# A change to a kernel

A Trainium2 kernel in raw Bass for eight cores. Each change is traced through the code before it is run; then its result is given, and at the end why.

## The inputs

From the reference program:

~~~python
kernel_name = 'mk_conv_attn_hybrid_d4_conv_nchw256_r4_e91ed0'
~~~

The reference program's inputs, by name, type and shape, before any split over the cores:

~~~text
x: float32 [4, 64, 32, 32]
L0_conv_ln1_w: float32 [2, 64]
L0_conv_ln1_b: float32 [2, 64]
L0_conv_in_proj_w: float32 [2, 256, 64]
L0_conv_conv_w: float32 [2, 128, 1, 3, 3]
L0_conv_conv_b: float32 [2, 128]
L0_conv_x_proj_w: float32 [2, 4, 36, 128]
L0_conv_dt_proj_w: float32 [2, 4, 128, 4]
L0_conv_dt_proj_b: float32 [2, 4, 128]
L0_conv_A_log: float32 [2, 512, 16]
L0_conv_Ds: float32 [2, 512]
L0_conv_out_norm_w: float32 [2, 128]
L0_conv_out_norm_b: float32 [2, 128]
L0_conv_out_proj_w: float32 [2, 64, 128]
L1_conv_w_reduce: float32 [16, 64]
L1_conv_b_reduce: float32 [16]
L1_conv_w_span: float32 [144, 16]
L1_conv_b_span: float32 [144]
L2_attn_Wh: float32 [64, 16]
L2_attn_bh: float32 [16]
L2_attn_Wl: float32 [64, 16]
L2_attn_bl: float32 [16]
L2_attn_Wg: float32 [64, 64]
L2_attn_bg: float32 [64]
L2_ffn_Wr: float32 [64, 8]
L2_ffn_br: float32 [8]
L2_ffn_ln_g: float32 [8, 64]
L2_ffn_ln_b: float32 [8, 64]
L2_ffn_W1: float32 [8, 64, 256]
L2_ffn_b1: float32 [8, 256]
L2_ffn_W2: float32 [8, 256, 64]
L2_ffn_b2: float32 [8, 64]
L3_attn_Wq: float32 [64, 32]
L3_attn_Wv: float32 [64, 32]
L3_attn_Vw: float32 [32]
L3_ffn_gate_w: float32 [16, 64]
L3_ffn_lattice_weights: float32 [16, 64, 64]
L3_ffn_out_w: float32 [64, 64]
L3_ffn_out_b: float32 [64]
L3_ffn_ln_g: float32 [64]
L3_ffn_ln_b: float32 [64]
~~~

## The kernel

This version passes the check below. Parts that the changes do not touch are left out, as marked.

~~~python
from contextlib import ExitStack
import concourse.bass as bass
from concourse import mybir
F32 = mybir.dt.float32
BF16 = mybir.dt.bfloat16
F32R = mybir.dt.float32r
ACT = mybir.ActivationFunctionType
ALU = mybir.AluOpType
AX = mybir.AxisListType
CORES, B, C, HW = 8, 4, 64, 32
SHARERS = CORES // B
L = HW * HW
HALF = L // 2
RUN = 4
MINE = HALF // SHARERS
PADW = HW + 2
LAYERS, DI, NS, KD, R = 2, 128, 16, 4, 4
DH = DI // 2
MS = NS // 2
PAIRS = KD * MS
UNITS = 2 * PAIRS
# ... lines 22 to 28 stand in the diff
QB = 2 * MINE // 128
E2, H2, TOP2 = 8, 256, 2
UN = 32
E3, TOP3 = 16, 6
PAIR_STEPS = 8
# ... lines 34 to 39 stand in the diff
    t, j = divmod(pair, PAIRS)
    return t * PAIRS + j // 2 * 2 + dh + 1
def nth_pair(pair):
    t, j = divmod(pair, PAIRS)
# ... lines 44 to 47 left out
def columns(spec):
    at, out = 0, {}
    for name, rows, cols, row0 in spec:
        out[name] = (at, rows, cols, row0)
# ... lines 52 to 59 stand in the diff
SHARED, SHARED_COLS = columns([
    ("same_center", C, 128, 0), ("mean_upper", 128, 128, 0), ("mean128", 128, 128, 0), ("eps6", 128, 1, 0), ("eps5", 128, 1, 0),
    ("center128", 128, 128, 0), ("fold", 128, DH, 0),
    ("ident", 128, 128, 0), ("center2", 128, 128, 0), ("mean2", 128, 128, 0),
    ("group", 128, 128, 0), ("causal", 128, 128 * SHARERS, 0), ("unmix", 128, 128, 0), ("mine", 128, SHARERS, 0),
    ("restart", 128, TB * E2 + QB * E3, 0),
    ("reduce", 128, 128, 0), ("b_reduce", 1, 128, 0), ("span", 128, TAPS * 128, 0),
    ("b_span", 128, TAPS, 0),
    ("Wh", 128, 2 * 128, 0), ("Wl", 128, 2 * 128, 0), ("Wg", 128, 2 * C, 0), ("bh", 128, 1, 0),
    ("bl", 128, 1, 0), ("bg", 128, C, 0),
    ("Wr", 128, 2 * E2, 0), ("br", 128, E2, 0), ("ln_g", 128, E2, 0), ("ln_b", 128, E2, 0),
    ("W1", 128, E2 * H2, 0), ("b1", 128, 2 * E2, 0), ("W2", 128, 2 * E2 * C, 0), ("b2", E2, C, 96),
    ("Wq", 128, 2 * 128, 0), ("Wv", 128, 2 * 128, 0), ("Vw", 128, PAIR_STEPS * 32, 0),
# ... lines 73 to 78 stand in the diff
        self.sem, self.per = sem, per
    def at(self, turn=0, j=None):
        return turn * self.per + (self.per if j is None else j)
def program(nc, x, entry_w, layer_w, shared_w, pick_w, select_w, out):
    ctx = ExitStack()
    with ctx:
# ... lines 85 to 88 left out
        def flag(name, per=1):
            return Flag(ctx.enter_context(nc.semaphore(name)), per)
        EW = [sb(f"entry_weights_{i}", [128, ENTRY_COLS]) for i in range(LAYERS)]
# ... lines 92 to 94 left out
        pick_bc = sb("pick_bc", [128, 2 * MS, 128], F32R)
# ... lines 96 to 98 left out
        def lw(layer, name, a=0, n=None):
            at, rows, cols, row0 = (ENTRY if name in ENTRY else LAYER)[name]
            table = (EW if name in ENTRY else LW)[layer]
            return table[row0:row0 + rows, at + a:at + (cols if n is None else a + n)]
        def sw(name, a=0, n=None):
            at, rows, cols, row0 = SHARED[name]
            return SW[row0:row0 + rows, at + a:at + (cols if n is None else a + n)]
        xs = sb("xs", [C, L])
        X = sb("X", [128, HALF])
        padded = sb("padded", [DI, PADW, PADW])
        zgate = sb("zgate", [DI, L])
        conv_sum = ysum = sb("ysum", [DI, L])
# ... lines 111 to 119 left out
        pick_in = delta[:, 0:2, :].rearrange("p a b -> p (a b)")
# ... lines 121 to 124 left out
        zeros = sb("zeros", [128, DH])
        in_bias = sb("in_bias", [DI, LAYERS, 2])
# ... lines 127 to 136 left out
        halves = [slice(h * HALF, (h + 1) * HALF) for h in range(2)]
        pool_sum = drive[:, 1, :]
# ... lines 139 to 141 left out
        next_sq, next_rs = b_all[:, 0, :], b_all[:, 1, :]
# ... lines 143 to 152 left out
        b1g = sb("b1g", [128, 2 * E2])
# ... lines 154 to 165 left out
        col = sb("col", [128, 8, TB])
# ... lines 167 to 173 left out
        P_y, P_b, P_c, P_m = pb("P_y"), pb("P_b"), pb("P_c"), pb("P_m")
        hid = parts[:, 0, 0:HALF]
        span_parts = pick_bc[:].rearrange("p a b -> p (a b)")[:, 0:TAPS * 128]
        ones = ysum[0:1, 0:HALF]
# ... lines 178 to 185 left out
        def turned_part(b, q):
            at = b * 128 + q * DH
            return turned_drive[:, :, at:at + DH].rearrange("p h (r c) -> p h r c", c=HW)
        def du_block(b):
            rows = 128 // HW
            return du_turned[:, b * rows:(b + 1) * rows].rearrange("p (h r) c -> p h r c", h=2)
        def image(ap):
            return ap.rearrange("p (a b) -> p a b", b=HW)
        def turned(ap):
# ... lines 195 to 202 stand in the diff
            return SHARERS * (128 * k + 16 * (PAIR_STEPS - s))
        def take_query(copy, a):
            rows = slice(32 * a, 32 * a + 32)
            return copy(query4[rows], P_m[rows, 0:2 * MINE].rearrange("p (g a) -> p a g", a=4)[:, a, :])
# ... lines 207 to 213 stand in the diff
        rate_exp, rate_out, last_half = map(flag, ("rate_exp", "rate_out", "last_half"))
        skip_sum = flag("skip_sum", 2)
        in_folded, prep_mm, prep_out = ([flag(f"{n}_{t}") for t in range(LAYERS)] for n in (
            "in_folded", "prep_mm", "prep_out"))
        ln_cen, ln_sq, ln_var, ln_rs, ln_out = (flag("ln_" + n, m) for n, m in (
# ... lines 219 to 222 left out
        act_tap, pool_tap = flag("act_tap", 2 * ACT_TAPS), flag("pool_tap", 2 * (ACT_TAPS - 1))
        conv_mm, u_ready, col_ready = flag("conv_mm", 2), flag("u_ready", 2), flag("col_ready")
        pick_out = flag("pick_out")
# ... lines 226 to 255 left out
        on_cen, on_sq, on_var, on_rs, on_out = (flag("on_" + n, m) for n, m in (
# ... lines 257 to 267 left out
        fold_mm, folded, x_one, x_two = (flag(n) for n in ("fold_mm", "folded", "x_one", "x_two"))
        weights_ready = flag("weights_ready", 5)
        SPAN_ONE, SPAN_TWO, SCALED, W1_ONE, W1_TWO = range(1, 6)
        group_mm, group_act, group_dve = flag("group_mm", 3), flag("group_act", 5), flag("group_dve", 5)
        MEAN, VAR, HID_MM = range(1, 4)
        TAKEN, SQUARED, LOGGED, ROOTED, HID_ONE = range(1, 6)
        NEGATED, FRAMED, _, FRAMED_ALL, HID_OUT = range(1, 6)
        tap_mm, tap_out, tap_pair, tap_sum = (flag(n, m) for n, m in (
            ("tap_mm", TAPS), ("tap_out", TAPS), ("tap_pair", TAP_PAIRS), ("tap_sum", TAPS - TAP_PAIRS)))
        inv_out = flag("inv_out", 2)
        lh_mm, lh_out, lh_two, g_mm, g_out = (flag(n, m) for n, m in (
# ... lines 279 to 301 left out
        pair_tanh, pair_mm = (flag(n, PAIR_STEPS * QB) for n in ("pair_tanh", "pair_mm"))
        sc_dve = flag("sc_dve", 5 * QB)
        sc_exp, sc_tr, sc_T, sc_av = (flag(n, QB) for n in ("sc_exp", "sc_tr", "sc_T", "sc_av"))
# ... lines 305 to 308 left out
        weight_banks = [P[:, c:c + 2 * MINE] for c in (0, HALF) for P in (P_b, P_c)]
        block = ctx.enter_context(nc.Block())
        @block.sync
# ... lines 312 to 318 stand in the diff
            sp.dma_start(LW[1][:], layer_w[1]).then_inc(layer_in[1].sem, 16)
            sp.dma_start(pick[:], select_w).then_inc(late_in.sem, 16)
            sp.dma_start(SW[:, SCAN_COLS:], shared_w[:, SCAN_COLS:]).then_inc(late_in.sem, 16)
            lower, upper = slice(0, DH), slice(DH, DI)
            for t in range(LAYERS):
                def store_rows(c):
                    sp.wait_ge(bc_copied.sem, bc_copied.at(t, c + 1))
                    sp.dma_start(bc_store[t, c], bc_rows[:]).then_inc(bc_written.sem, 16)
                def load_rows(i):
                    load, j = t * LOADS + i, i - 1 if i % 2 else i + 1
                    kk, m = divmod(j, MS)
                    if i % 16 == 0:
                        sp.wait_ge(bc_written.sem, bc_written.at(t, 16 * (i // 16 + 1)))
                    if load >= 3:
                        sp.wait_ge(*used(load - 3))
                    for q, rows in enumerate((lower, upper)):
                        row = bc_store[t, kk // 2, 2 * NS * (i % 2) + NS * (kk % 2) + q * MS + m, :]
                        sp.dma_start(slots[load % 3][rows], row.unsqueeze(0).broadcast_to([DH, L])).then_inc(
                            slot_in[load % 3].sem, 16)
                def spread_steps(kk):
                    g, i = t * KD + kk, kk % 2
                    sp.wait_ge(delta_out.sem, delta_out.at(t, kk + 2))
                    if g >= 2:
                        sp.wait_ge(exp_out.sem, (g - 1) * 2 * MS)
                    for rows in (lower, upper):
                        sp.dma_start(step_low[rows, i, :], delta[lower, kk, :]).then_inc(low_step.sem, 16)
# ... lines 345 to 351 left out
                def upper_steps(kk):
                    sp.wait_ge(*spread(t, kk, 0))
                    sp.dma_start(step_high[lower, kk, :], delta[upper, kk, :]).then_inc(high_step.sem, 16)
                def upper_du(kk):
                    sp.wait_ge(*spread(t, kk, 0, of_du=True))
                    sp.wait_ge(du_mm.sem, du_mm.at(t, kk + 2))
                    sp.dma_start(du_high[lower, kk % 2, :], du_high[upper, kk % 2, :]).then_inc(high_du.sem, 16)
# ... lines 359 to 372 left out
            sp.wait_ge(y_ready.sem, y_ready.at())
            sp.dma_start(out, result[:]).then_inc(stored.sem, 16)
            sp.wait_ge(stored.sem, 16)
        @block.gpsimd
# ... lines 377 to 382 stand in the diff
                        pool.wait_ge(act_tap.sem, act_tap.at(t, h * ACT_TAPS + i + 1))
                        if i > 1:
                            pool.wait_ge(pool_tap.sem, pool_tap.at(t, h * (ACT_TAPS - 1) + i - 1))
                        nc.gpsimd.tensor_tensor(pool_sum[:, part], scaled_taps[h * ACT_TAPS] if i == 1 else pool_sum[:, part],
                                                scaled_taps[h * ACT_TAPS + i], ALU.add).then_inc(pool_tap.sem, 1)
                def delta_u(kk):
                    g = t * KD + kk
# ... lines 390 to 392 left out
                    nc.gpsimd.tensor_tensor(du_high[:, kk % 2, :], delta[:, kk, :], (u_row if kk < 2 else u_col)[:],
                                            ALU.mult).then_inc(du_pool.sem, 1)
                def drives(j):
# ... lines 396 to 398 left out
                    for dh in range(2):
# ... lines 400 to 404 left out
                        nc.gpsimd.tensor_tensor(drives_of[dh], (du_high if dh else du_low)[:, kk % 2, :],
                                                slots[load % 3], ALU.mult).then_inc(drive_out.sem, 1)
# ... lines 407 to 442 left out
                for j in TURNED:
                    kk, m = divmod(j, MS)
                    if m == MS // 2 and kk + 1 < KD:
# ... lines 446 to 449 left out
            pool.wait_ge(scaled.sem, scaled.at(LAYERS - 1))
            nc.gpsimd.memset(framed[:, HROWS + 1, :], 0.0).then_inc(cleared.sem, 1)
            pool.wait_ge(on_cen.sem, on_cen.at(LAYERS - 1))
# ... lines 453 to 458 stand in the diff
                rows = slice(32 * g, 32 * g + 32)
                last = nc.gpsimd.tensor_tensor(span_parts[rows], sw("span")[rows], span_parts[rows], ALU.subtract)
            last.then_inc(weights_ready.sem, 1)
            for i in range(TAP_PAIRS):
                pool.wait_ge(tap_out.sem, 2 * i + 2)
# ... lines 464 to 469 stand in the diff
            last.then_inc(weights_ready.sem, 1)
            pool.wait_ge(weights_ready.sem, SCALED)
            pool.wait_ge(c_mm.sem, c_mm.at(LAYERS - 1))
            nc.gpsimd.tensor_copy(W1_parts[0], sw("W1")).then_inc(weights_ready.sem, 1)
            pool.wait_ge(weights_ready.sem, W1_ONE)
            pool.wait_ge(s_mm.sem, s_mm.at())
            nc.gpsimd.tensor_tensor(W1_parts[1], sw("W1"), W1_parts[0], ALU.subtract).then_inc(weights_ready.sem, 1)
            pool.wait_ge(tap_out.sem, tap_out.at())
            nc.gpsimd.memset(w_parts, 0.0).then_inc(cleared.sem, 1)
            for h, rows in enumerate(own):
                pool.wait_ge(*((x_two.sem, h) if h else (cleared.sem, WEIGHTS)))
                pool.wait_ge(x_one.sem, h + 1)
                nc.gpsimd.tensor_tensor(x_parts[own[1 - h], h, :], normed2[rows], x_parts[rows, h, :],
# ... lines 483 to 489 stand in the diff
                for h, part in enumerate(pieces):
                    act.wait_ge(cen.sem, cen.at(turn, h + 1))
                    nc.scalar.activation(sq[:, part], P[:, banks[h]], ACT.Square).then_inc(done.sem, 1)
            def inverse_root(var, root, turn, eps, P, rs, pieces, banks):
                for h, part in enumerate(pieces):
                    act.wait_ge(var.sem, var.at(turn, h + 1))
                    nc.scalar.activation(rs[:, part], P[:, banks[h]], ACT.Ln, bias=sw(eps)).then_inc(root.sem, 1)
                    act.wait_ge(root.sem, root.at(turn, 2 * h + 1))
                    nc.scalar.activation(rs[:, part], rs[:, part], ACT.Exp, scale=-0.5).then_inc(root.sem, 1)
            def rates(t):
                act.wait_ge(layer_in[t].sem, layer_in[t].at())
                nc.scalar.activation(A_exp[:, t, :], lw(t, "A_log"), ACT.Exp).then_inc(rate_exp.sem, 1)
# ... lines 502 to 512 stand in the diff
                    act.wait_ge(x_mm.sem, x_mm.at(t, h + 1))
                    r0 = 1 + h * HW // 2
                    nc.scalar.activation(padded[:, r0:r0 + HW // 2, 1:1 + HW], image(P_c[:, part]), ACT.Identity,
                                         bias=in_bias[:, t, 0:1]).then_inc(pad_full.sem, 1)
                for h in range(2):
                    act.wait_ge(pad_full.sem, pad_full.at(t, h + 1))
                    for i in range(ACT_TAPS):
                        dy, dx = divmod(PE_TAPS + i, 3)
                        r0 = dy + h * HW // 2
                        nc.scalar.activation(image(scaled_taps[h * ACT_TAPS + i]),
                                             padded[:, r0:r0 + HW // 2, dx:dx + HW], ACT.Identity,
                                             scale=lw(t, "conv_w", PE_TAPS + i, 1)).then_inc(act_tap.sem, 1)
                act.wait_ge(z_mm.sem, z_mm.at(t))
                nc.scalar.activation(zgate[:], P_m[:], ACT.Silu, bias=in_bias[:, t, 1:2]).then_inc(z_gate.sem, 1)
                if t == 0:
                    act.wait_ge(layer_in[1].sem, layer_in[1].at())
                    for j, name in enumerate(("in_x", "in_z")):
# ... lines 530 to 536 stand in the diff
                    nc.scalar.activation(u_row[:, part], conv_sum[:, part], ACT.Silu,
                                         bias=lw(t, "conv_b")).then_inc(u_ready.sem, 1)
                nc.scalar.preload_act_table_set("softplus")
                def take_step(kk):
                    act.wait_ge(dt_mm.sem, dt_mm.at(t, kk + 2))
                    nc.scalar.activation(delta[:, kk, :], (P_y, P_c)[kk % 2][:], ACT.Identity,
                                         bias=lw(t, "dt_b", ORDER[kk], 1)).then_inc(soft_in.sem, 1)
                if t:
                    act.wait_ge(high_step.sem, high_step.at(t - 1))
                else:
                    act.wait_ge(pick_out.sem, 1)
                for h, part in enumerate(halves):
                    act.wait_ge(dt_mm.sem, dt_mm.at(t, h + 1))
                    nc.scalar.activation(delta[:, 0, part], P_m[:, part], ACT.Softplus,
                                         bias=lw(t, "dt_b", ORDER[0], 1)).then_inc(delta_out.sem, 1)
# ... lines 552 to 664 left out
            def exp_act(b):
                N = pair_keys(BLOCKS[b], 0)
# ... lines 667 to 669 left out
            def turned_act(b):
                N = pair_keys(BLOCKS[b], 0)
# ... lines 672 to 741 left out
            for b, k in enumerate(BLOCKS):
                for s in range(PAIR_STEPS):
# ... lines 744 to 758 left out
                    if g == 2:
                        act.wait_ge(pair_in.sem, V_TOKENS)
                        nc.scalar.copy(u_col[:, 0:HALF], P_c[:, 0:HALF]).then_inc(vt_out.sem, 1)
# ... lines 762 to 769 left out
            for i, rows in enumerate(own):
                for half_rows in own:
                    last = nc.scalar.copy(twice[half_rows, i * MINE:(i + 1) * MINE], normed_mine[rows])
            last.then_inc(dup_out.sem, 1)
            top_exp_act(top_lat, E3)
            top_turn_act(top_lat)
            norm_act(n_last, "eps5")
        @block.vector
# ... lines 778 to 794 stand in the diff
                for h, step in CONV_ORDER:
                    part, tap = halves[h], PE_TAPS + ACT_TAPS + step
                    total = image(conv_sum[:, part])
                    if step:
                        dve.wait_ge(conv_tap.sem, conv_tap.at(t, conv_place(h, step - 1)))
# ... lines 800 to 814 stand in the diff
                            ins = nc.vector.scalar_tensor_tensor(total, shifted, w, total, ALU.mult, ALU.add)
                    ins.then_inc(conv_tap.sem, 1)
                dve.wait_ge(u_ready.sem, u_ready.at(t))
                dve.wait_ge(z_mm.sem, z_mm.at(t))
                nc.vector.tensor_copy(image(u_col[:]), turned(u_row[:])).then_inc(col_ready.sem, 1)
                dve.wait_ge(rate_exp.sem, rate_exp.at(t))
                nc.vector.tensor_scalar(A_neg[:, t, :], A_exp[:, t, :], -1.0, None, ALU.mult).then_inc(rate_out.sem, 1)
                if t:
                    dve.wait_ge(drive_out.sem, drive_out.at(t - 1))
                for h, part in enumerate(halves):
                    dve.wait_ge(delta_out.sem, delta_out.at(t, h + 1))
                    nc.vector.tensor_tensor(du_high[:, 0, part], delta[:, 0, part], u_row[:, part],
                                            ALU.mult).then_inc(du_dve.sem, 1)
# ... lines 828 to 831 left out
                nc.vector.tensor_copy(bc_rows[:], P_b[64:128]).then_inc(bc_copied.sem, 1)
                dve.wait_ge(du_mm.sem, du_mm.at(t, 2))
                nc.vector.tensor_copy(du_turned[:, HW // 2:], image(P_y[:, halves[1]])).then_inc(du_half.sem, 1)
# ... lines 835 to 950 left out
            def max_dve(b):
                base, N, P = 5 * b, pair_keys(BLOCKS[b], 0), (P_y, P_b)[b % 2]
                masked = P[:, N - 128 * SHARERS:N]
                dve.wait_ge(pair_mm.sem, pair_mm.at(0, PAIR_STEPS * (b + 1)))
                nc.vector.tensor_tensor(masked, masked, sw("causal"), ALU.add).then_inc(sc_dve.sem, 1)
                dve.wait_ge(sc_dve.sem, sc_dve.at(0, base + 1))
                nc.vector.tensor_reduce(col[:, 0, b:b + 1], P[:, 0:N], AX.X, ALU.max).then_inc(sc_dve.sem, 1)
                dve.wait_ge(sc_dve.sem, sc_dve.at(0, base + 2))
                nc.vector.tensor_scalar(col[:, 1, b:b + 1], col[:, 0, b:b + 1], -1.0, None, ALU.mult).then_inc(sc_dve.sem, 1)
            def scale_dve(b):
                base = 5 * b
                dve.wait_ge(sc_exp.sem, sc_exp.at(0, b + 1))
                nc.vector.reciprocal(col[:, 3, b:b + 1], col[:, 2, b:b + 1]).then_inc(sc_dve.sem, 1)
# ... lines 964 to 966 left out
                nc.vector.tensor_scalar(unmixed[:, b % 2, :], sw("unmix"), col[:, 3, b:b + 1], None, ALU.mult).then_inc(sc_dve.sem, 1)
            def take_mine(out, src, part):
                runs = lambda ap, r: ap.rearrange("p (g r a) -> p r g a", r=SHARERS, a=RUN)[:, r]
                to = out[:].rearrange("p (g a) -> p g a", a=RUN)
                nc.vector.tensor_scalar(to, runs(src, 0), sw("mine", 0, 1), None, ALU.mult).then_inc(mine.sem, 1)
                dve.wait_ge(mine.sem, part)
                nc.vector.scalar_tensor_tensor(to, runs(src, 1), sw("mine", 1, 1), to, ALU.mult, ALU.add).then_inc(mine.sem, 1)
# ... lines 974 to 980 stand in the diff
                                  (framed[own[1], 0:1, 1:1 + HW], own[0], X[own[0], HALF - HW:])):
                nc.vector.tensor_scalar(to, image(src), col[rows, 1, 0:1], col[rows, 4, 0:1], ALU.add,
                                        ALU.mult).then_inc(group_dve.sem, 1)
            dve.wait_ge(group_dve.sem, FRAMED_ALL)
            dve.wait_ge(group_act.sem, HID_ONE)
            nc.vector.scalar_tensor_tensor(hid[own[1]], P_m[own[1], 0:HALF], 0.0, hid[own[1]], ALU.max,
                                           ALU.subtract).then_inc(group_dve.sem, 1)
            for tap in range(TAPS):
                dy, dx = divmod(tap, 3)
                dve.wait_ge(tap_mm.sem, tap_mm.at(0, tap + 1))
                nc.vector.scalar_tensor_tensor(
                    image(tapped[tap]), image(tap_banks[tap % 4]), sw("b_span", tap, 1),
                    framed[:, dy:dy + HROWS, dx:dx + HW], ALU.add, ALU.mult).then_inc(tap_out.sem, 1)
            dve.wait_ge(tap_sum.sem, tap_sum.at())
            for part in quarters:
                nc.vector.tensor_tensor(X[:, part], X[:, part], P_y[:, part], ALU.add).then_inc(inv_out.sem, 1)
# ... lines 997 to 999 left out
            nc.vector.scalar_tensor_tensor(hk[rows], P_b[rows], sw("bh")[rows], hk[rows], ALU.add,
                                           ALU.subtract).then_inc(lh_two.sem, 1)
            dve.wait_ge(lh_out.sem, 2)
            for i, part in enumerate(halves):
                if i:
                    nc.vector.memset(g_one[:, :, own[1]], 1.0).then_inc(g_out.sem, 1)
                    dve.wait_ge(g_mm.sem, g_mm.at())
                    nc.vector.tensor_tensor(g_one[:, :, own[0]], P_c[:, 0:TB * C].rearrange("p (t c) -> p t c", t=TB),
                                            sw("bg").unsqueeze(1).broadcast_to([128, TB, C]), ALU.add).then_inc(g_out.sem, 1)
                for rows in (slice(32, 64), slice(96, 128)):
                    nc.vector.scalar_tensor_tensor(lq[rows, part], P_m[rows, part], sw("bl")[rows], lq[rows, part],
                                                   ALU.add, ALU.subtract).then_inc(lh_two.sem, 1)
            for n in range(TB):
                dve.wait_ge(s_mm.sem, s_mm.at(0, n + 1))
                nc.vector.tensor_reduce(col[:, 0, n:n + 1], (P_b, P_c)[n % 2][:], AX.X, ALU.max).then_inc(s_max.sem, 1)
                dve.wait_ge(s_max.sem, s_max.at(0, n + 1))
# ... lines 1016 to 1022 stand in the diff
            dve.wait_ge(skip_out.sem, skip_out.at())
            for h, part in enumerate(halves):
                rows = own[h]
                dve.wait_ge(den.sem, den.at(0, 2 * h + 2))
                nc.vector.tensor_tensor(sq[rows, part], P_y[own[0], part], rs[own[0], part],
                                        ALU.mult).then_inc(attn_out.sem, 1)
                dve.wait_ge(attn_out.sem, attn_out.at(0, 2 * h + 1))
                nc.vector.tensor_tensor(X[rows], X[rows], sq[rows, part], ALU.add).then_inc(attn_out.sem, 1)
            norm_dve(n_ffn, normed)
            dve.wait_ge(cleared.sem, WEIGHTS)
# ... lines 1033 to 1035 left out
            for h, part in enumerate(halves):
                dve.wait_ge(top_expert.tr.sem, h + 1)
                nc.vector.tensor_copy(wT[96:96 + E2, part], P_m[96:96 + E2, part]).then_inc(plain_wT.sem, 1)
            for e in range(E2):
                for h, part in enumerate(halves):
# ... lines 1041 to 1044 left out
                    nc.vector.tensor_tensor(
                        gated[e % 2][:, :, part], hidden[:, 2 * (e % 2):2 * (e % 2) + 2, part],
                        P_m[:, part].unsqueeze(1).broadcast_to([128, 2, HALF]), ALU.mult).then_inc(gate_out.sem, 1)
# ... lines 1048 to 1094 left out
            for j in range(E3 // 2):
# ... lines 1096 to 1098 left out
                nc.vector.tensor_tensor(mixed[j // 2 % 2][:, j % 2, 0:2 * MINE], twice, weight_banks[j % 4],
                                        ALU.mult).then_inc(mix_out.sem, 1)
            dve.wait_ge(lat_mm.sem, lat_mm.at())
            for part in n_last.pieces:
                nc.vector.scalar_tensor_tensor(h3[:, part], P_y[:, part], sw("out_b"), normed_mine[:, part], ALU.add,
                                               ALU.add).then_inc(h3_out.sem, 1)
            for h, part in enumerate(n_last.pieces):
                dve.wait_ge(n_last.rs.sem, n_last.rs.at(n_last.turn, 2 * h + 2))
                nc.vector.scalar_tensor_tensor(nrm[:, part], P_m[:, n_last.banks[h]], sw("g3"), rs[:, part], ALU.mult,
                                               ALU.mult).then_inc(last_out.sem, 1)
                dve.wait_ge(last_out.sem, last_out.at(0, h + 1))
                nc.vector.scalar_tensor_tensor(result[:, part], nrm[:, part], sw("b3"), X_mine[:, part], ALU.add,
                                               ALU.add).then_inc(y_ready.sem, 1)
        @block.tensor
        def _(pe):
# ... lines 1114 to 1116 left out
                for part in halves:
                    last = half(out, lhsT, rhs, part, start, stop)
                return last
# ... lines 1120 to 1141 stand in the diff
                if t == 0:
                    prepare(t, P_m)
                keep_warm(2)
                pe.wait_ge(in_folded[t].sem, 1)
# ... lines 1146 to 1152 stand in the diff
                    pe.wait_ge(x_out.sem, t)
                for h in range(2):
                    for tap in range(PE_TAPS):
                        dy, dx = divmod(tap, 3)
                        r0 = dy + h * HW // 2
                        last = nc.tensor.matmul(
                            P_b[:, halves[h]], lw(t, "conv", tap * DI, DI),
                            padded[:, r0:r0 + HW // 2, dx:dx + HW],
                            start=tap == 0, stop=tap == PE_TAPS - 1)
                    last.then_inc(conv_mm.sem, 1)
# ... lines 1163 to 1165 left out
                def project_turned(c, P):
                    for b in range(TB):
                        last = nc.tensor.matmul(P[:, b * 2 * NS:(b + 1) * 2 * NS],
                                                (u_col if c else u_row)[:, b * 128:b * 128 + 128],
                                                lw(t, "xproj", c * 128 + 64, 2 * NS), start=True, stop=True)
                    last.then_inc(b_mm.sem, 1)
                def turn_du(kk, P, blocks):
                    for b in blocks:
                        last = nc.tensor.transpose(P[:, b * 128:b * 128 + 128],
                                                   du_high[:, kk % 2, b * 128:b * 128 + 128], sw("ident"))
                    last.then_inc(du_mm.sem, 1)
                def turn_drive(pair, dh):
                    for b in range(TB):
                        last = nc.tensor.transpose((P_m, P_b)[dh][:, b * 128:b * 128 + 128],
# ... lines 1180 to 1187 stand in the diff
                    half(P_m, W_dt[:, t, ORDER[0] * DI:(ORDER[0] + 1) * DI], u_row[:], part).then_inc(dt_mm.sem, 1)
# ... lines 1189 to 1195 stand in the diff
                    turn_du(0, P_y, range(h * TB // 2, (h + 1) * TB // 2))
                pe.wait_ge(b_out.sem, b_out.at(t, 1))
                time_steps(1)
                pe.wait_ge(pick_out.sem, 1)
                def spread_c(pair):
                    kk, m = divmod(pair - t * PAIRS, MS)
                    product(P_c, pick_bc[0:64, MS * (kk % 2) + m, :], parts[0:64, kk // 2, :]).then_inc(c_mm.sem, 1)
# ... lines 1203 to 1231 left out
                product(P_y, lw(t, "xproj", 128, 128), u_col[:]).then_inc(proj_mm.sem, 1)
# ... lines 1233 to 1286 left out
                for h, part in enumerate(halves):
                    pe.wait_ge(y_out.sem, y_out.at(t, h + 2))
                    half(P_m, sw("center128"), ysum[:], part).then_inc(on_cen.sem, 1)
# ... lines 1290 to 1295 stand in the diff
            def norm_pe(f, src, ready, first, step=1, turn=0, warm=0, bank=P_y):
                keep_warm(warm, bank)
                for h, part in enumerate(f.pieces):
                    pe.wait_ge(ready.sem, ready.at(turn, first + h * step))
                    nc.tensor.matmul(P_m[:, f.banks[h]], sw("center2"), src[:, part],
                                     start=True, stop=True).then_inc(f.cen.sem, 1)
                for h, part in enumerate(f.pieces):
                    pe.wait_ge(f.sq.sem, f.sq.at(f.turn, h + 1))
                    nc.tensor.matmul(P_b[:, f.banks[h]], sw("mean2"), sq[:, part],
# ... lines 1305 to 1313 left out
            def top_turn_pe(f):
                for j in range(2, TOP_STEPS - 3, 3):
                    pe.wait_ge(f.dve.sem, f.dve.at(f.turn, j))
                    keep_warm(1)
                pe.wait_ge(f.dve.sem, f.dve.at(f.turn))
                for t in range(f.blocks):
                    last = nc.tensor.transpose(P_m[:, f.at[t]:f.at[t] + 128],
# ... lines 1321 to 1334 stand in the diff
            keep_warm(2)
            pe.wait_ge(weights_ready.sem, SPAN_TWO)
            pe.wait_ge(group_dve.sem, HID_OUT)
            def kernel_map(tap):
                if tap >= 4:
                    pe.wait_ge(tap_out.sem, tap_out.at(0, tap - 3))
                nc.tensor.matmul(tap_banks[tap % 4], span_parts[:, tap * 128:tap * 128 + 128], hid,
                                 start=True, stop=True).then_inc(tap_mm.sem, 1)
            def sum_taps(i, ready):
                pe.wait_ge(*ready)
                nc.tensor.matmul(P_y[:, 0:HALF], sw("ident"), tapped[i], start=i == 0,
# ... lines 1346 to 1357 stand in the diff
                for i, part in enumerate(halves):
                    last = nc.tensor.matmul(P[:, part], sw(w, i * 128, 128), normed, start=True, stop=True)
                last.then_inc(lh_mm.sem, 1)
            for t in range(TB):
                i, j = divmod(t, TB // 2)
# ... lines 1363 to 1372 stand in the diff
                if n == 1:
                    pe.wait_ge(g_out.sem, g_out.at())
                if n >= 2:
                    pe.wait_ge(s_exp.sem, s_exp.at(0, n - 1))
                product((P_b, P_c)[n % 2], lq[:, n * 128:n * 128 + 128], hk).then_inc(s_mm.sem, 1)
            def exp_turn(n):
                pe.wait_ge(s_exp.sem, s_exp.at(0, n + 1))
                if n == 0:
                    pe.wait_ge(lh_two.sem, lh_two.at())
# ... lines 1382 to 1387 left out
            def values(n):
                pe.wait_ge(s_T.sem, s_T.at(0, n + 1))
                if n == TB // 2:
                    pe.wait_ge(folded.sem, 1)
# ... lines 1392 to 1481 left out
            for b, k in enumerate(BLOCKS):
                P = (P_y, P_b)[b % 2]
                if b >= 2:
                    pe.wait_ge(sc_exp.sem, sc_exp.at(0, b - 1))
                elif b:
                    pe.wait_ge(v4_out.sem, v4_out.at())
                for s in range(PAIR_STEPS):
                    g, N = PAIR_STEPS * b + s, pair_keys(k, s)
                    pe.wait_ge(pair_tanh.sem, pair_tanh.at(0, g + 1))
                    for c0 in range(0, N, HALF):
                        c1 = min(N, c0 + HALF)
                        for q in range(4):
                            last = nc.tensor.matmul(P[32 * q:32 * q + 32, c0:c1],
# ... lines 1495 to 1501 stand in the diff
                            last = nc.tensor.matmul(P_c[:, HALF + j * C:HALF + j * C + C], sw("lattice", at * 128, 128),
                                                    sw("out_w", i * C, C), start=True, stop=True)
                        last.then_inc(lattice_mm.sem, 1)
# ... lines 1505 to 1508 left out
            mean_pe(QB - 2)
            turn_pe(QB - 1)
            mean_pe(QB - 1)
# ... lines 1512 to 1537 left out
    for name, part in parts.items():
        at, rows, n, row0 = table[name]
        a[row0:row0 + rows, at:at + n] = np.reshape(part, (rows, n))
    return a
def layer_arrays(p, i):
# ... lines 1543 to 1555 left out
    entry = packed(ENTRY, ENTRY_COLS, dict(
        in_x=tall(g("in_proj_w")[:DI].T), in_z=tall(g("in_proj_w")[DI:].T),
        dt_down=by_rank(xp[:, :R]), dt_up=by_rank(g("dt_proj_w").transpose(0, 2, 1)),
        ln1_w=np.tile(g("ln1_w"), 2), ln1_b=np.tile(g("ln1_b"), 2), conv=diag, xproj=proj.T))
# ... lines 1560 to 1562 left out
def shared_arrays(p, r):
# ... lines 1564 to 1579 left out
    group = np.kron(eye(C // 2), np.full((2, 2), 1 / (2 * L), np.float32))
    return packed(SHARED, SHARED_COLS, dict(
# ... lines 1582 to 1586 left out
        group=np.tile(group, (2, 2)),
# ... lines 1588 to 1591 left out
        eps6=np.full(128, 1e-6, np.float32), eps5=np.full(128, 1e-5, np.float32),
# ... lines 1593 to 1598 left out
        ln_b=stack(f("L2_ffn_ln_b").T), W1=stack(f("L2_ffn_W1").transpose(1, 0, 2)),
        b1=f("L2_ffn_b1").reshape(2 * E2, 128).T,
# ... lines 1601 to 1606 left out
def kernel(**inputs):
# ... lines 1608 to 1615 left out
    entry_w, layer_w = map(np.stack, zip(*(layer_arrays(inputs, i) for i in range(LAYERS))))
    pick_c = np.zeros((128, 2, MS, 2, DH), np.float32)
    for part in range(2):
# ... lines 1619 to 1632 left out
    ins = [nc.dram_tensor("in_" + name, a.shape, mybir.dt.from_np(a.dtype), kind="ExternalInput").ap()
# ... lines 1634 to 1641 left out
~~~

## The check

Each version is built for the chip and then run in the instruction-level simulator with its race detector on. The run must end, and the outputs must be finite and agree with the reference within bounds. A version can fail by a data race, a semaphore race, a deadlock, NaN or inf, wrong values, a read of memory that it has not written, or a refusal by the build. The simulator fills memory that was never written with NaN and refuses most reads of bytes that still belong to an earlier tile.

## Change 1, to the kernel above

~~~diff
--- before.py
+++ after.py
@@ -22,7 +22,7 @@
 ORDER = (0, 2, 1, 3)
 TAPS, PE_TAPS, ACT_TAPS = 9, 3, 3
 CONV_STEPS = TAPS - PE_TAPS - ACT_TAPS + 2
-CONV_ORDER = ((0, 0), (0, 1), (0, 2), (1, 0), (1, 1), (0, 3), (0, 4), (1, 2), (1, 3), (1, 4))
+CONV_ORDER = ((0, 0), (1, 0), (0, 1), (1, 1), (0, 2), (0, 3), (0, 4), (1, 2), (1, 3), (1, 4))
 HID = C // 4
 TAP_PAIRS = 3
 TB = L // 128
@@ -34,6 +34,7 @@
 SKIP_PAIRS = (8, 10)
 BLOCKS = (1, 3, 2, 0)
 LOADS = PAIRS
+FOLDED = HALF + 256
 TURNED = tuple(range(0, PAIRS, 2))
 def nth_unit(n):
     pair, dh = divmod(n, 2)
@@ -52,8 +53,8 @@
         at += cols
     return out, at
 ENTRY, ENTRY_COLS = columns([
-    ("in_x", 128, DI, 0), ("in_z", 128, DI, 0), ("dt_down", R, KD * DI, 0), ("dt_up", R, KD * DI, 0),
-    ("ln1_w", 128, 1, 0), ("ln1_b", 128, 1, 0), ("conv", DI, PE_TAPS * DI, 0), ("xproj", DI, 2 * 128, 0)])
+    ("in_x", 128, DI, 0), ("in_z", 128, DI, 0), ("ln1_w", 128, 1, 0), ("ln1_b", 128, 1, 0),
+    ("dt_down", R, KD * DI, 0), ("dt_up", R, KD * DI, 0), ("conv", DI, PE_TAPS * DI, 0), ("xproj", DI, 2 * 128, 0)])
 LAYER, LAYER_COLS = columns([
     ("conv_w", DI, TAPS, 0), ("conv_b", DI, 1, 0), ("dt_b", DI, KD, 0), ("A_log", DI, KD * NS, 0),
     ("Ds", DI, KD, 0), ("on_w", DI, 1, 0), ("on_b", DI, 1, 0), ("out", C, DI, 0)])
@@ -73,6 +74,7 @@
     ("gate", 128, 2 * E3, 0), ("lattice", 128, E3 // 2 * C, 0), ("out_w", 128, 128, 0), ("out_b", 128, 1, 0),
     ("g3", 128, 1, 0), ("b3", 128, 1, 0)])
 SCAN_COLS = SHARED["ident"][0]
+FIRST_COLS = ENTRY["dt_down"][0]
 TOP_STEPS = 15
 class Flag:
     def __init__(self, sem, per):
@@ -195,8 +197,9 @@
             return ap.rearrange("p (b a) -> p a b", b=HW)
         def conv_place(h, step):
             return CONV_ORDER.index((h, step)) + 1
+        def take_bias(copy, t, P):
+            return copy(in_bias[:, t, :], P[:, HALF:HALF + 2])
         def take_prepared(copy, t, P):
-            copy(in_bias[:, t, :], P[:, HALF:HALF + 2])
             copy(join_w[:, t, :], P[:, HALF + 128:HALF + 256])
             return copy(W_dt[:, t, :], P[:, 0:KD * DI])
         def pair_keys(k, s):
@@ -207,7 +210,7 @@
         def pair_columns(k, s, q):
             c = 32 * k + 4 * (PAIR_STEPS - 1 - s) + q
             return slice(c, c + 1)
-        x_in, early_in, pick_arrived = (flag(n, 16) for n in ("x_in", "early_in", "pick_arrived"))
+        x_in, early_in, first_in, pick_arrived = (flag(n, 16) for n in ("x_in", "early_in", "first_in", "pick_arrived"))
         layer_in, late_in = [flag(f"layer_in_{t}", 32) for t in range(LAYERS)], flag("late_in", 32)
         cleared = flag("cleared", 5)
         ZEROS, PADDED, FRAME, ONES, WEIGHTS = range(1, 6)
@@ -312,7 +315,8 @@
         def _(sp):
             sp.dma_start(xs[:], x).then_inc(x_in.sem, 16)
             sp.dma_start(SW[:, 0:SCAN_COLS], shared_w[:, 0:SCAN_COLS]).then_inc(early_in.sem, 16)
-            sp.dma_start(EW[0][:], entry_w[0]).then_inc(layer_in[0].sem, 16)
+            sp.dma_start(EW[0][:, 0:FIRST_COLS], entry_w[0, :, 0:FIRST_COLS]).then_inc(first_in.sem, 16)
+            sp.dma_start(EW[0][:, FIRST_COLS:], entry_w[0, :, FIRST_COLS:]).then_inc(layer_in[0].sem, 16)
             sp.dma_start(LW[0][:], layer_w[0]).then_inc(layer_in[0].sem, 16)
             sp.dma_start(pick_in, pick_w).then_inc(pick_arrived.sem, 16)
             sp.dma_start(EW[1][:], entry_w[1]).then_inc(layer_in[1].sem, 16)
@@ -377,6 +381,8 @@
         def _(pool):
             nc.gpsimd.memset(zeros[:], 0.0).then_inc(cleared.sem, 1)
             nc.gpsimd.memset(padded[:], 0.0).then_inc(cleared.sem, 1)
+            pool.wait_ge(pick_arrived.sem, 16)
+            nc.gpsimd.tensor_copy(pick_bc[:].rearrange("p a b -> p (a b)"), pick_in).then_inc(pick_out.sem, 1)
             for t in range(LAYERS):
                 for h, part in enumerate(halves):
                     for i in range(1, ACT_TAPS):
@@ -453,6 +459,7 @@
             nc.gpsimd.memset(ones, 1.0).then_inc(cleared.sem, 1)
             pool.wait_ge(late_in.sem, late_in.at())
             pool.wait_ge(c_mm.sem, c_mm.at(LAYERS - 1))
+            pool.wait_ge(on_out.sem, on_out.at(LAYERS - 1))
             nc.gpsimd.tensor_copy(span_parts, sw("span")).then_inc(weights_ready.sem, 1)
             pool.wait_ge(weights_ready.sem, SPAN_ONE)
             for g in (1, 3):
@@ -464,6 +471,7 @@
                 a, b = tapped[2 * i:2 * i + 2]
                 nc.gpsimd.tensor_tensor(a, a, b, ALU.add).then_inc(tap_pair.sem, 1)
             pool.wait_ge(fold_mm.sem, 1)
+            pool.wait_ge(lh_two.sem, lh_two.at())
             for e in range(E2):
                 last = nc.gpsimd.tensor_scalar(sw("W1", e * H2, H2), sw("W1", e * H2, H2),
                                                sw("ln_g", e, 1), None, ALU.mult)
@@ -483,7 +491,6 @@
                                         ALU.subtract).then_inc(x_two.sem, 1)
         @block.scalar
         def _(act):
-            act.wait_ge(x_in.sem, 16)
             act.wait_ge(early_in.sem, 16)
             act.wait_ge(cleared.sem, PADDED)
             def square(cen, done, turn, P, sq, pieces, banks):
@@ -502,11 +509,9 @@
             nc.scalar.preload_act_table_set("natural_log_exp_and_others")
             for t in range(LAYERS):
                 square(ln_cen, ln_sq, t, P_b, next_sq, halves, halves)
+                inverse_root(ln_var, ln_rs, t, "eps6", P_c, next_rs, halves, halves)
                 if t == 0:
-                    act.wait_ge(pick_arrived.sem, 16)
-                    nc.scalar.copy(pick_bc[:].rearrange("p a b -> p (a b)"), pick_in).then_inc(pick_out.sem, 1)
                     rates(0)
-                inverse_root(ln_var, ln_rs, t, "eps6", P_c, next_rs, halves, halves)
                 nc.scalar.preload_act_table_set("silu_and_others")
                 act.wait_ge(prep_out[t].sem, 1)
                 for h, part in enumerate(halves):
@@ -530,7 +535,8 @@
                         last = nc.scalar.activation(in_w[:, 1, j * DI:(j + 1) * DI], lw(1, name), ACT.Identity,
                                                     scale=lw(1, "ln1_w"))
                     last.then_inc(in_folded[1].sem, 1)
-                    act.wait_ge(prep_mm[1].sem, 1)
+                    act.wait_ge(prep_mm[1].sem, 2)
+                    take_bias(nc.scalar.copy, 1, P_y).then_inc(prep_out[1].sem, 1)
                     take_prepared(nc.scalar.copy, 1, P_y).then_inc(prep_out[1].sem, 1)
                 for h, part in enumerate(halves):
                     act.wait_ge(conv_tap.sem, conv_tap.at(t, conv_place(h, CONV_STEPS - 1)))
@@ -778,17 +784,19 @@
         def _(dve):
             for t in range(LAYERS):
                 if t == 0:
-                    dve.wait_ge(layer_in[t].sem, layer_in[t].at())
+                    dve.wait_ge(first_in.sem, 16)
                     for j, name in enumerate(("in_x", "in_z")):
                         last = nc.vector.tensor_scalar(in_w[:, t, j * DI:(j + 1) * DI], lw(t, name), lw(t, "ln1_w"),
                                                        None, ALU.mult)
                     last.then_inc(in_folded[t].sem, 1)
+                    dve.wait_ge(prep_mm[t].sem, 1)
+                    take_bias(nc.vector.tensor_copy, t, P_y).then_inc(prep_out[t].sem, 1)
                 for h, part in enumerate(halves):
                     dve.wait_ge(ln_rs.sem, ln_rs.at(t, 2 * h + 2))
                     nc.vector.tensor_tensor(next_nrm[:, part], P_b[:, part], next_rs[:, part], ALU.mult).then_inc(ln_out.sem, 1)
                 if t == 0:
-                    dve.wait_ge(prep_mm[t].sem, 1)
-                    take_prepared(nc.vector.tensor_copy, t, P_m).then_inc(prep_out[t].sem, 1)
+                    dve.wait_ge(prep_mm[t].sem, 2)
+                    take_prepared(nc.vector.tensor_copy, t, P_y).then_inc(prep_out[t].sem, 1)
                 else:
                     nc.vector.tensor_copy(xs[:], P_b[0:C]).then_inc(x_out.sem, 1)
                 nc.vector.tensor_reduce(D_sum[:, t:t + 1], lw(t, "Ds"), AX.X, ALU.add).then_inc(skip_sum.sem, 1)
@@ -800,15 +808,17 @@
                     else:
                         dve.wait_ge(pad_full.sem, pad_full.at(t))
                     if tap == TAPS:
-                        dve.wait_ge(conv_mm.sem, conv_mm.at(t, h + 1))
+                        dve.wait_ge(pool_tap.sem, pool_tap.at(t, (h + 1) * (ACT_TAPS - 1)))
+                        ins = nc.vector.tensor_tensor(P_b[:, part], P_b[:, part], pool_sum[:, part], ALU.add)
+                    elif tap > TAPS:
                         ins = nc.vector.tensor_tensor(conv_sum[:, part], conv_sum[:, part], P_b[:, part], ALU.add)
-                    elif tap > TAPS:
-                        dve.wait_ge(pool_tap.sem, pool_tap.at(t, (h + 1) * (ACT_TAPS - 1)))
-                        ins = nc.vector.tensor_tensor(conv_sum[:, part], conv_sum[:, part], pool_sum[:, part], ALU.add)
                     else:
                         dy, dx = divmod(tap, 3)
                         r0 = dy + h * HW // 2
                         shifted, w = padded[:, r0:r0 + HW // 2, dx:dx + HW], lw(t, "conv_w", tap, 1)
+                        if tap + 1 == TAPS:
+                            dve.wait_ge(conv_mm.sem, conv_mm.at(t, h + 1))
+                            total = image(P_b[:, part])
                         if step == 0:
                             ins = nc.vector.tensor_scalar(total, shifted, w, None, ALU.mult)
                         else:
@@ -974,7 +984,7 @@
             dve.wait_ge(late_in.sem, late_in.at())
             dve.wait_ge(cleared.sem, FRAME)
             dve.wait_ge(group_mm.sem, MEAN)
-            nc.vector.tensor_scalar(col[:, 1, 0:1], P_m[:, 0:1], -1.0, None, ALU.mult).then_inc(group_dve.sem, 1)
+            nc.vector.tensor_scalar(col[:, 1, 0:1], P_m[:, HALF:HALF + 1], -1.0, None, ALU.mult).then_inc(group_dve.sem, 1)
             dve.wait_ge(group_act.sem, ROOTED)
             for to, rows, src in ((framed[:, 1:1 + HROWS, 1:1 + HW], slice(0, 128), X[:]),
                                   (framed[own[0], 1 + HROWS:, 1:1 + HW], own[1], X[own[1], 0:HW]),
@@ -1016,7 +1026,7 @@
                 nc.vector.tensor_scalar(col[:, 1, n:n + 1], col[:, 0, n:n + 1], -1.0, None, ALU.mult).then_inc(s_neg.sem, 1)
                 if n == 1:
                     dve.wait_ge(fold_mm.sem, 1)
-                    nc.vector.tensor_tensor(b1g[:], P_y[:, HALF:HALF + 2 * E2], sw("b1"), ALU.add).then_inc(folded.sem, 1)
+                    nc.vector.tensor_tensor(b1g[:], P_y[:, FOLDED:FOLDED + 2 * E2], sw("b1"), ALU.add).then_inc(folded.sem, 1)
                 if n == 0:
                     dve.wait_ge(n_attn.out.sem, n_attn.out.at(n_attn.turn))
                     nc.vector.tensor_tensor(X[:], X[:], normed, ALU.add).then_inc(skip_out.sem, 1)
@@ -1120,22 +1130,37 @@
             def keep_warm(n, P=P_y):
                 for _ in range(n):
                     nc.tensor.matmul(P[:, HALF:HALF + 256], sw("center128"), SW[:, 0:256], start=True, stop=True)
+            def prepare_bias(t, P):
+                for j, name in enumerate(("in_x", "in_z")):
+                    last = nc.tensor.matmul(P[:, HALF + j:HALF + j + 1], lw(t, name), lw(t, "ln1_b"), start=True, stop=True)
+                last.then_inc(prep_mm[t].sem, 1)
+            def prepare_bias(t, P):
+                for j, name in enumerate(("in_x", "in_z")):
+                    last = nc.tensor.matmul(P[:, HALF + j:HALF + j + 1], lw(t, name), lw(t, "ln1_b"), start=True, stop=True)
+                last.then_inc(prep_mm[t].sem, 1)
             def prepare(t, P):
                 pe.wait_ge(layer_in[t].sem, layer_in[t].at())
                 for k in range(KD):
                     nc.tensor.matmul(P[:, k * DI:(k + 1) * DI], lw(t, "dt_down", k * DI, DI), lw(t, "dt_up", k * DI, DI),
                                      start=True, stop=True)
-                for j, name in enumerate(("in_x", "in_z")):
-                    nc.tensor.matmul(P[:, HALF + j:HALF + j + 1], lw(t, name), lw(t, "ln1_b"), start=True, stop=True)
                 nc.tensor.matmul(P[:, HALF + 128:HALF + 256], lw(t, "out"), sw("same_center"),
                                  start=True, stop=True).then_inc(prep_mm[t].sem, 1)
+            def fold_bias(a, z):
+                for r in range(a, z):
+                    last = nc.tensor.matmul(P_y[:, FOLDED + r:FOLDED + r + 1], sw("W1", r * 128, 128)[0:C],
+                                            sw("ln_b", r // 2, 1)[0:C], start=True, stop=True)
+                return last
             for t in range(LAYERS):
                 if t == 0:
+                    pe.wait_ge(cleared.sem, PADDED)
+                    for _ in range(3):
+                        nc.tensor.matmul(P_c[0:DH, 0:HALF], zeros[:], padded[:, 1:1 + HW // 2, 1:1 + HW], start=True, stop=True)
                     pe.wait_ge(x_in.sem, 16)
                     pe.wait_ge(early_in.sem, 16)
-                    pe.wait_ge(cleared.sem, ZEROS)
                     for part in halves:
                         half(P_b, sw("same_center"), xs, part).then_inc(ln_cen.sem, 1)
+                    pe.wait_ge(first_in.sem, 16)
+                    prepare_bias(t, P_y)
                 for h, part in enumerate(halves):
                     pe.wait_ge(ln_sq.sem, ln_sq.at(t, h + 1))
                     half(P_c, sw("mean_upper"), next_sq, part).then_inc(ln_var.sem, 1)
@@ -1146,7 +1171,8 @@
                 for h, part in enumerate(halves):
                     pe.wait_ge(ln_out.sem, ln_out.at(t, h + 1))
                     half(P_c, in_w[:, t, 0:DI], next_nrm, part).then_inc(x_mm.sem, 1)
-                pe.wait_ge(prep_out[t].sem, 1)
+                if t == 0:
+                    prepare(t, P_y)
                 product(P_m, in_w[:, t, DI:2 * DI], next_nrm).then_inc(z_mm.sem, 1)
                 pe.wait_ge(pad_full.sem, pad_full.at(t))
                 if t:
@@ -1180,8 +1206,11 @@
                                                    turned_drive[:, dh, b * 128:b * 128 + 128], sw("ident"))
                     last.then_inc(drive_turned.sem, 1)
                 if t == 0:
+                    pe.wait_ge(prep_out[0].sem, 2)
+                    pe.wait_ge(layer_in[1].sem, layer_in[1].at())
+                    prepare_bias(1, P_y)
                     prepare(1, P_y)
-                keep_warm(1, P_y if t else P_c)
+                keep_warm(4, P_c)
                 pe.wait_ge(z_gate.sem, z_gate.at(t))
                 for h, part in enumerate(halves):
                     pe.wait_ge(u_ready.sem, u_ready.at(t, h + 1))
@@ -1189,7 +1218,7 @@
                 product(P_b, lw(t, "xproj", 0, 128), u_row[:]).then_inc(proj_mm.sem, 1)
                 project_turned(0, P_c)
                 if t == 0:
-                    pe.wait_ge(prep_out[1].sem, 1)
+                    pe.wait_ge(prep_out[1].sem, 2)
                     pe.wait_ge(late_in.sem, late_in.at())
                 for h in range(2):
                     pe.wait_ge(du_dve.sem, du_dve.at(t, h + 1))
@@ -1290,6 +1319,8 @@
                 for h, part in enumerate(halves):
                     pe.wait_ge(on_sq.sem, on_sq.at(t, h + 1))
                     half(P_c, sw("mean128"), sq, part).then_inc(on_var.sem, 1)
+                if t + 1 == LAYERS:
+                    fold_bias(0, 7)
                 for h, part in enumerate(halves):
                     pe.wait_ge(on_out.sem, on_out.at(t, h + 3))
                     join(join_w[:, t, :], nrm, part, stop=True).then_inc(ln_cen.sem, 1)
@@ -1321,14 +1352,16 @@
                                                w_parts[:, t].rearrange("p a b -> p (a b)"), sw("ident"))
                     if (t + 1) % (f.blocks // 2) == 0:
                         last.then_inc(f.tr.sem, 1)
+            fold_bias(7, 10)
+            pe.wait_ge(cleared.sem, ONES)
+            nc.tensor.matmul(P_m[:, 0:HALF], sw("b_reduce"), ones, start=True, stop=False)
             pe.wait_ge(group_act.sem, TAKEN)
-            nc.tensor.matmul(P_m[:, 0:1], sw("group"), col[:, 0, 0:1], start=True, stop=True).then_inc(group_mm.sem, 1)
-            keep_warm(4)
+            nc.tensor.matmul(P_m[:, HALF:HALF + 1], sw("group"), col[:, 0, 0:1], start=True,
+                             stop=True).then_inc(group_mm.sem, 1)
+            fold_bias(10, 14)
             pe.wait_ge(group_act.sem, SQUARED)
             nc.tensor.matmul(P_b[:, 0:1], sw("group"), col[:, 2, 0:1], start=True, stop=True).then_inc(group_mm.sem, 1)
-            pe.wait_ge(cleared.sem, ONES)
-            nc.tensor.matmul(P_m[:, 0:HALF], sw("b_reduce"), ones, start=True, stop=False)
-            keep_warm(2)
+            fold_bias(14, 2 * E2).then_inc(fold_mm.sem, 1)
             pe.wait_ge(group_dve.sem, FRAMED)
             nc.tensor.matmul(P_m[:, 0:HALF], sw("reduce"), framed[:, 1:1 + HROWS, 1:1 + HW],
                              start=False, stop=True).then_inc(group_mm.sem, 1)
@@ -1346,12 +1379,8 @@
                                  stop=i == TAPS - 1).then_inc(tap_sum.sem, 1)
             for tap in range(TAPS):
                 kernel_map(tap)
-                if tap >= 6:
-                    i = tap - 6
-                    sum_taps(2 * i, (tap_pair.sem, i + 1))
-                    if i:
-                        sum_taps(5 + i, (tap_out.sem, 6 + i))
-            sum_taps(TAPS - 1, (tap_out.sem, TAPS))
+            for i in (0, 2, 6, 7, 4, 8):
+                sum_taps(i, (tap_out.sem, i + 1) if i >= 2 * TAP_PAIRS else (tap_pair.sem, i // 2 + 1))
             norm_pe(n_attn, X[:], inv_out, 1)
             pe.wait_ge(n_attn.out.sem, n_attn.out.at(n_attn.turn))
             for P, w in ((P_b, "Wh"), (P_m, "Wl")):
@@ -1363,10 +1392,6 @@
                 last = nc.tensor.matmul(P_c[:, t * C:t * C + C], normed[:, j * 128:j * 128 + 128],
                                         sw("Wg", i * C, C), start=True, stop=True)
             last.then_inc(g_mm.sem, 1)
-            for r in range(2 * E2):
-                last = nc.tensor.matmul(P_y[:, HALF + r:HALF + r + 1], sw("W1", r * 128, 128)[0:C],
-                                        sw("ln_b", r // 2, 1)[0:C], start=True, stop=True)
-            last.then_inc(fold_mm.sem, 1)
             def scores(n):
                 if n % (TB // 2) == 0:
                     pe.wait_ge(lh_two.sem, 5 if n else 3)
@@ -1495,7 +1520,8 @@
                                                     sw("Vw", 32 * (PAIR_STEPS - 1 - s), 32),
                                                     sums[g % 4][:, q, c0:c1], start=s == 0, stop=s == PAIR_STEPS - 1)
                     last.then_inc(pair_mm.sem, 1)
-                    keep_warm(1, P_m)
+                    if b + 1 < QB:
+                        keep_warm(1, P_m)
                     if b == 1 and s == 1:
                         for j in range(E3 // 2):
                             i, at = divmod(j, E3 // 4)
~~~

### Trace

1. The diff, in order.
- `CONV_ORDER` is permuted.
- `FOLDED = HALF + 256` is added.
- ENTRY columns are reordered, and `FIRST_COLS` marks where `dt_down` starts.
- `take_prepared` loses the bias copy; `take_bias` holds it.
- A `first_in` semaphore is added, and the `EW[0]` load is split in two.
- The copy of `pick_bc` moves from ACT to Pool. Pool gains waits on `on_out` and `lh_two`. ACT loses its `x_in` wait, and `inverse_root` precedes `rates(0)`.
- Layer 1 on ACT waits `prep_mm[1]` 2 and increments `prep_out[1]` twice.
- DVE in layer 0 waits `first_in`, then `prep_mm[0]` 1 for the bias, then 2 for the rest, all read from P_y.
- Convolution: tap 8 and the pool sum now accumulate into P_b.
- The group mean moves to P_m column HALF, and b1g is read at FOLDED.
- PE: `prepare_bias` (defined twice), `fold_bias`, a warm-up with `zeros`/`padded`, `prepare(t, P_y)` after x_mm, new layer 1 preparation waits, and more `keep_warm` on P_c.
- The fold matmuls are spread out, the tap sums reordered, and one late `keep_warm` is made conditional.

2. Convolution order. Half 0 has steps 0,1,2,3,4 at places 1,3,5,6,7; half 1 has them at places 2,4,8,9,10. Each step follows its predecessor. Step 2 is tap 8, so `tap + 1 == TAPS` holds and `total = image(P_b[:, part])` after `conv_mm.at(t, h + 1)`. The instruction computes shifted*w + P_b, with one PSUM input and one SBUF input. Step 3 adds `pool_sum` into P_b after the pool wait, and step 4 adds P_b to `conv_sum`, which holds taps 6 and 7. All nine taps are counted once. P_b half 0 is its own 2 KiB bank, so PE work on half 1 does not share it. This closes on `dve.wait_ge(conv_mm.sem, ...)`.

3. First loads. `in_x`, `in_z`, `ln1_w` and `ln1_b` lie below `FIRST_COLS` = 258. DVE and PE both wait `first_in` 16, which one DMA supplies. Does DVE later read `lw(0, "Ds")` or conv_w without `layer_in`? It waits `prep_mm[0]` 2, whose second increment follows PE's `pe.wait_ge(layer_in[t].sem, layer_in[t].at())`. Closed.

4. Warm-up with `padded`. The first line of PE work waits `cleared` PADDED, so both memsets are done. ACT overwrites `padded` only after x_mm, which PE issues later; matmuls complete in program order by the Trainium skill's TensorE page. The P_c results are overwritten by `start=True` products. Closed.

5. Pick copy on Pool. It reads `pick_in` (inside `delta`) after `pick_arrived` 16. ACT writes `delta[:, 0]` in layer 0 only after `act.wait_ge(pick_out.sem, 1)`. Both operands are in SBUF, legal for GpSimd. Closed.

6. Layer 0 preparation on PE, in full issue order. The hunk starting at old line 1120 ends at old line 1141, and the next starts at 1146. Lines 1142 to 1145 are printed and unchanged: `if t == 0:`, `prepare(t, P_m)`, `keep_warm(2)`, `pe.wait_ge(in_folded[t].sem, 1)`. The offset agrees: 1130 + 37 = 1167, plus four lines is 1171, the next hunk's new start. Therefore the new stream is:
- ln_cen products on P_b;
- wait `first_in`, `prepare_bias(0, P_y)`: writes P_y[:, 512:514], `prep_mm[0]` = 1;
- wait `ln_sq`, mean products into P_c;
- `prepare(0, P_m)`: wait `layer_in[0]` 32, writes P_m, `prep_mm[0]` = 2;
- `keep_warm(2)`, default P_y: writes P_y[:, 512:768] twice;
- wait `in_folded[0]` 1, wait `ln_out`, x_mm;
- `prepare(0, P_y)`: writes P_y[:, 0:512] and P_y[:, 640:768], `prep_mm[0]` = 3.

7. Is the bias read ordered before `keep_warm(2)`? DVE does `dve.wait_ge(prep_mm[t].sem, 1)` and then copies P_y[:, 512:514], incrementing `prep_out[0]` to 1. PE reaches `keep_warm(2)` after waits on `ln_sq` and `layer_in[0]` only. `ln_sq` comes from ACT's `square`, which waits on `ln_cen` and nothing of DVE's; `layer_in[0]` comes from DMAs. No PE wait on `prep_out[0]` or anything later in DVE's stream stands before `keep_warm(2)`. Its output covers columns 512 to 767, including the two bias columns. The write and DVE's read touch the same bytes and the same bank with no order. `in_folded[0]` is incremented by DVE before the bias copy, and its wait stands after `keep_warm(2)`, so it orders nothing here. This is a race.

8. Is the second read ordered? DVE, after its two `ln_out` increments, waits `prep_mm[0]` 2 and runs `take_prepared(nc.vector.tensor_copy, t, P_y)`. Value 2 is already supplied by `prepare(0, P_m)`. The P_y writes carry value 3. DVE thus reads P_y[:, 640:768] and P_y[:, 0:512] while PE may still be in x_mm or writing there. On an early read the first bank has not been written by any printed line. The collision of PE write and DVE read in one bank is also the `PSUM_COLLISION` error in the Trainium skill's PSUM page. This follows the race of step 7 in program order.

9. Layer 1 preparation. PE waits `prep_out[0]` 2, then prepares in P_y; `prep_mm[1]` reaches 1 and 2. ACT waits 2 and raises `prep_out[1]` to 2, for which PE waits. The added `keep_warm(4, P_c)` no longer touches P_y. The repeated `prepare_bias` definition only rebinds the same body. No deadlock here.

10. Fold columns. FOLDED = 768 to 783 lies just beyond the `keep_warm` range 512:768 and outside the tap sums in 0:512. Pool scales W1 only after `fold_mm` 1, and the last `fold_bias(14, 16)` increments it. `b1g` reads the same columns after `fold_mm`. The loop pieces 0-7, 7-10, 10-14, 14-16 cover all sixteen. Closed.

11. Group mean. P_m[:, 512:513] is written with `start=True` in bank 1, while the open `b_reduce` accumulation sits in bank 0; the zero region is one bank, so the open group survives. Tap sums: 0, 2, 6, 7, 4, 8, with i = 0 starting and 8 stopping; pairs cover 1, 3, 5. Closed.

12. Forecast. The earliest fault is step 7: the kept `keep_warm(2)` writes over P_y[:, 512:514] with no wait on DVE's bias copy. Step 8 adds a second unordered pair because the kept `prepare(t, P_m)` satisfies the count meant for P_y. Both are absent orderings on every schedule; a possible read of unwritten memory for `W_dt` ranks behind them. A data race should be reported first.

Verdict before the run: it fails with a data race (chance of passing: 3 in 100).

### Result

The version failed with a data race.

~~~text
PsumBankConflict: PSUM bank conflict (core 0): PE WRITE(P_y) and the earlier DVE READ(P_y) both use PSUM bank 1, partitions 0-31, and nothing orders them: the earlier instruction is DVE instruction #3 and engine PE is only synchronized with DVE instructions through #0.
Prior Instruction I-2136 : DVE TensorCopy wait:S[prep_mm_0]>=1 out=[dt.float32@in_bias_set:[[4, 128], [1, 2]]] in=[dt.float32@P_y_set+512:[[1024, 128], [1, 2]]]  update:S[prep_out_0]++1
Current Instruction I-3509 :  PE Matmult out=[dt.float32@P_y_set+512:[[1024, 128], [1, 256]]] in=[dt.float32@shared_weights_set:[[8362, 128], [1, 256]], dt.float32@shared_weights_set+386:[[8362, 128], [1, 128]]] start_tensor_calc=True stop_tensor_calc=True tile_size=(128, 128) tile_position=(0, 0) 
~~~

## Trying a fix

Step 7 found it: I-2136 is DVE's bias copy of P_y[:, 512:514], and I-3509 is `keep_warm(2)` writing 512:768 in bank 1. Layer 0 needs its warm-up in P_m; dropping the leftover `prepare(t, P_m)` also returns count 2 to P_y, the slip of step 8.

~~~diff
--- before.py
+++ after.py
@@ -1165,7 +1165,5 @@
                     pe.wait_ge(ln_sq.sem, ln_sq.at(t, h + 1))
                     half(P_c, sw("mean_upper"), next_sq, part).then_inc(ln_var.sem, 1)
-                if t == 0:
-                    prepare(t, P_m)
-                keep_warm(2)
+                keep_warm(2, P_y if t else P_m)
                 pe.wait_ge(in_folded[t].sem, 1)
                 for h, part in enumerate(halves):
~~~

In layer 0 no printed reader uses P_m before z_mm. The bias copy precedes both `ln_out` increments, for which PE waits before `prepare(t, P_y)`, so bank 1 is ordered. `prep_mm[0]` now ends at 2, raised after the P_y writes, and no wait asks for 3. Layer 1 keeps its old warm-up. The risk is a second fault in left-out lines, around the fold columns or the moved group mean; it weighs little. Chance of passing: 87 in 100.

The patched version passed the check.

The pass, in the simulator and not on a chip, confirms that the warm-up and the bias copy no longer meet. The patch cures the fault, adds no wait and gives up no part of the change. A layer 0 wait on `prep_out[0]` 1 before the warm-up would also order the pair. Dropping `prepare(t, P_m)` was not run alone, so its separate effect is not proven.

## Why change 1 failed

The deciding rule is in the message and on the Trainium skill's PSUM page: a PE write and a DVE read of one bank and quadrant need an order. Before the change the bias was read from P_m, so a warm-up in P_y met no reader.

On a chip an overlap raises `PSUM_COLLISION`, and an early warm-up would replace the bias; how often is not run.

The trace in hindsight. The forecast was right. Step 7 decided it, resting on step 6, which recovered the kept lines between two hunks; its recount, 1130 + 37 = 1167 and four lines to 1171, holds.

Step 7 is false in "after waits on `ln_sq` and `layer_in[0]` only": PE also waited on `cleared`, `x_in`, `early_in` and `first_in`. None comes from DVE, so the finding stands. Step 6 promises the full issue order but leaves out the three opening warm-up matmuls and the waits before the `ln_cen` products; those matmuls write only P_c, so its result is not changed.

The second fault, step 8, is in the printed code, but no run reported it. The patched version lacks it. The pass settles for the simulator the doubts closed in steps 2, 5, 9, 10 and 11.

To carry over. When a PSUM result moves to another buffer, list every kept matmul in its bank and quadrants, default-argument warm-ups included, and for each one issued after the result is written find what orders it after the reader, or, where it writes other columns, before or after the reader. Where a preparation is split, recount which call supplies each semaphore value.
